# A change to a kernel

A Trainium2 kernel in raw Bass. Each change is traced through the code before it is run; then its result is given, and at the end why.

## The inputs

From the reference program:

~~~python
kernel_name = 'mk_decoder_preln_d1_seqx_r4_8a4c88'
~~~

The reference program's inputs, by name, type and shape:

~~~text
x: float32 [4, 1024, 256]
ctx_1024: float32 [4, 154, 256]
L0_attn_W_in: float32 [256, 1024]
L0_attn_conv_w: float32 [512, 4]
L0_attn_conv_b: float32 [512]
L0_attn_W_x: float32 [512, 32]
L0_attn_W_dt: float32 [512, 512]
L0_attn_b_dt: float32 [512]
L0_attn_A_log: float32 [512, 16]
L0_attn_D: float32 [512]
L0_attn_W_out: float32 [512, 256]
L0_xattn_hW: float32 [256, 256]
L0_xattn_hb: float32 [256]
L0_xattn_cW: float32 [256, 256]
L0_xattn_cb: float32 [256]
L0_xattn_qW: float32 [256, 256]
L0_xattn_qb: float32 [256]
L0_xattn_kW: float32 [256, 256]
L0_xattn_kb: float32 [256]
L0_xattn_vW: float32 [256, 256]
L0_xattn_vb: float32 [256]
L0_xattn_oW: float32 [256, 256]
L0_xattn_ob: float32 [256]
L0_ffn_norm_weight: float32 [256]
L0_ffn_gate_weight: bfloat16 [8, 256]
L0_ffn_gate_bias: bfloat16 [8]
L0_ffn_mlp1_weight: bfloat16 [8, 512, 256]
L0_ffn_mlp1_bias: bfloat16 [8, 512]
L0_ffn_mlp2_weight: bfloat16 [8, 256, 256]
L0_ffn_mlp2_bias: bfloat16 [8, 256]
~~~

## The kernel

This version passes the check below. Parts that the changes do not touch are left out, as marked.

~~~python
from contextlib import ExitStack
import concourse.bass as bass
from concourse import mybir
F32 = mybir.dt.float32
BF16 = mybir.dt.bfloat16
U32 = mybir.dt.uint32
ACT = mybir.ActivationFunctionType
ALU = mybir.AluOpType
AX_X = mybir.AxisListType.X
P = 128
HALF = 512
EPS = 1e-5
LIMIT = 7.0
ALPHA = 1.702
STEP_CAP = 30.0
def decoder_layer(nc, t, out):
    B, S, D = t["x"].shape
    DI = t["W_dt"].shape[0]
    N = t["A_log"].shape[1]
    KTAPS = t["conv_w"].shape[1]
    PAD = KTAPS - 1
    E = t["gate_wT"].shape[1]
    I = t["mlp2_wT"].shape[1]
    LK = t["ctxT"].shape[1] // B
    DK, CT, TT = D // P, DI // P, S // P
    NH = S // HALF
    TH = TT // NH
    KEYS = LK // 2
    ALLK = B * LK
    assert NH == 2 and DK == 2 and I == 2 * P and LK % 2 == 0 and KEYS <= P and E * NH == N
    bd = nc.dram_tensor("b_rows", (B * N, S), F32, kind="Internal").ap()
    combd = nc.dram_tensor("combine_rows", (B * E, S), F32, kind="Internal").ap()
# ... lines 33 to 38 stand in the diff
    with ExitStack() as ctx:
        def sb(name, shape, dt=F32):
            return ctx.enter_context(nc.sbuf_tensor(name, shape, dt))
        def sem(name):
            return ctx.enter_context(nc.semaphore(name))
        w_in = sb("w_in", [P, DK, 2 * DI])
        w_dt = sb("w_dt", [P, CT, DI])
        w_out = sb("w_out", [P, CT, D])
# ... lines 47 to 51 left out
        w2 = sb("w2", [P, E * 2 * D])
        bias1 = sb("bias1", [P, E * 4])
# ... lines 54 to 61 left out
        ident = sb("ident", [P, P])
# ... lines 63 to 66 left out
        shift = sb("shift", [P, 3])
        xt = sb("xt", [P, TT, D])
# ... lines 69 to 72 left out
        dtu = sb("dtu", [P, CT, S])
        b_bc = sb("b_bc", [P, NH, HALF])
        c_tok = sb("c_tok", [P, TT, N])
        stage = sb("stage", [P, TT, DI])
# ... lines 77 to 79 left out
        work = sb("work", [P, 10240])
        wbc = sb("wbc", [P, 2, HALF])
# ... lines 82 to 85 left out
        ssq = sb("ssq", [P, TT])
        mx = sb("mx", [P, TT])
# ... lines 88 to 99 stand in the diff
        TANH_AT = 8192
        NORM_AT = TANH_AT - 8 * TT
        stats = work[:, NORM_AT:NORM_AT + 6 * TT].rearrange("p (a n) -> p a n", n=6)
        mv = work[:, NORM_AT + 6 * TT:TANH_AT].rearrange("p (a n) -> p a n", n=2)
# ... lines 104 to 148 left out
        ps = ctx.enter_context(nc.psum_tensor("ps", [P, 8, HALF], F32))
# ... lines 150 to 156 left out
        act_scaled = sem("act_scaled")
# ... lines 158 to 160 left out
        fold_stored = sem("fold_stored")
        kv_loaded = sem("kv_loaded")
# ... lines 163 to 168 stand in the diff
        comb_stored = sem("comb_stored")
        b_loaded = [sem("b_loaded0"), sem("b_loaded1")]
        wbc_loaded = [sem("wbc_loaded0"), sem("wbc_loaded1")]
# ... lines 172 to 187 left out
        dtu_ready = [sem("dtu_ready_first"), sem("dtu_ready_last")]
        exp_ready = sem("exp_ready")
        dbu_ready = sem("dbu_ready")
        scan_done = sem("scan_done")
        hT_ready = sem("hT_ready")
        hT_used = sem("hT_used")
        p1_ready = sem("p1_ready")
        g_ready = sem("g_ready")
        l_ready = sem("l_ready")
        t_ready = sem("t_ready")
        neg_ready = sem("neg_ready")
        lin_ready = sem("lin_ready")
        u_ready = sem("u_ready")
        a_ready = sem("a_ready")
        aw_ready = sem("aw_ready")
        p2_ready = sem("p2_ready")
# ... lines 204 to 210 left out
        x16_ready = sem("x16_ready")
# ... lines 212 to 217 left out
        halves = range(NH)
        def x_jobs(tiles):
            return [("X", d, c) for d in tiles for c in halves]
        steps = [("S", d, c) for c in halves for d in range(CT)]
        BATCH = CT * NH - 3
# ... lines 223 to 257 left out
            def wait_taken(self, eng, job):
                by_dve = job in self.taken[1]
                eng.wait_ge(dve_freed if by_dve else act_freed,
                            self.before[1 + by_dve] + self.taken[by_dve].index(job) + 1)
# ... lines 262 to 279 left out
        def wait_apart(eng, sem, value):
            eng.wait_ge(sem, value)
            eng.sem_inc(passed, 1)
# ... lines 283 to 289 left out
        KCH = ALLK // 2
        assert KCH <= HALF
# ... lines 292 to 313 stand in the diff
            phases(phase_between(0))
            loop(0, None)
            with eng.Fori(1, B) as b:
# ... lines 317 to 321 left out
        def _(sp):
            def load_x(b, dst, loaded):
                for c in halves:
                    sp.dma_start(dst[:, c * TH:(c + 1) * TH, :],
                                 x_rows[bass.ds(b * S + c * HALF, HALF), :].rearrange("(a p) d -> p a d", p=P)
                                 ).then_inc(loaded[c], 16)
# ... lines 328 to 339 left out
            sp.dma_start(w1[:, :].rearrange("p (e k f) -> p e k f", e=E, k=DK),
                         t["mlp1_wT"].rearrange("e (k p) f -> p e k f", p=P)).then_inc(w_late, 16)
            sp.dma_start(bias1_raw[:, :], t["mlp1_bT"]).then_inc(w_late, 16)
            sp.dma_start(bias2_raw[32:32 + E, :], t["mlp2_b"]).then_inc(w_late, 16)
# ... lines 344 to 350 stand in the diff
                         vo_all.rearrange("p (b f) -> p b f", b=B)).then_inc(fold_stored, 16)
            sp.dma_start(k_rowd.rearrange("b (o f) -> o b f", o=1), k_row.rearrange("o (b f) -> o b f", b=B)
                         ).then_inc(fold_stored, 16)
# ... lines 354 to 359 stand in the diff
                    load_x(b, xn_a, x_in)
                if r is not None:
                    ph.wait_taken(sp, ("V", TT - 1, 0))
                    sp.dma_start(x2d[bass.ds(r * S, S), :].rearrange("(a p) d -> p a d", p=P),
                                 xt[:, :, :]).then_inc(x2_stored, 16)
                if b is not None:
# ... lines 366 to 369 left out
                    sp.dma_start(rows[0:1, 0:LK], k_rowd[bass.ds(b, 1), :]).then_inc(kv_loaded, 16)
                    ph.wait_taken(sp, ("B", 0, NH - 1))
# ... lines 372 to 380 stand in the diff
                if b is not None:
                    wait_apart(sp, b_stored, b * 16 + 16)
            def loop(b, bp):
# ... lines 384 to 394 left out
                def loads(hf, first, last):
# ... lines 396 to 409 stand in the diff
                                             ).then_inc(wbc_loaded[par], 16)
                loads(0, 0, ITS)
# ... lines 412 to 420 left out
            sp.sem_inc(out_stored, STORE_CREDIT)
            over_rows(sp, phases, loop)
            sp.wait_ge(out_stored, B * 2 * 16 + STORE_CREDIT)
# ... lines 424 to 430 stand in the diff
            pool.memset(ones, 1.0).then_inc(consts, 1)
            pool.memset(minus_half[:, :], -0.5).then_inc(consts, 1)
            pool.iota(iota[:, 0, :], [[1, E]], base=0, channel_multiplier=0,
# ... lines 434 to 438 left out
            pool.tensor_copy(ident16[:, :], ident[:, :]).then_inc(consts, 1)
            def norm_scale(n, row, c):
                tiles = slice(c * TH, (c + 1) * TH)
                pool.wait_ge(ve_ready[n], row * NH + c + 1)
                pool.tensor_tensor(rstd[:, tiles], ve[:, tiles], minus_half[:, tiles], ALU.pow
                                   ).then_inc(rstd_ready[n], 1)
            def phases(ph):
                r, b = ph.c_row, ph.a_row
                if r is not None:
                    for c in halves:
                        for d in range(CT // 2):
                            ph.wait_taken(pool, ("Y", d, c))
                            cols = slice(c * HALF, (c + 1) * HALF)
                            pool.tensor_tensor(xc[:, d, cols], xc[:, d, cols], dt[:, d, cols],
                                               ALU.mult).then_inc(gated[0], 1)
# ... lines 454 to 460 left out
                if b is not None:
                    ph.wait_mm(pool, ("T2" if r is not None else "T", DK - 1, NH - 1))
                    pool.sem_inc(passed, 1)
                    pool.memset(stage[:, :, :], 0.0).then_inc(y_zeroed, 1)
# ... lines 465 to 468 left out
                if b is not None:
                    for job in steps[0:BATCH]:
                        _, d, c = job
                        ph.wait_taken(pool, job)
                        cols = slice(c * HALF, (c + 1) * HALF)
# ... lines 474 to 507 stand in the diff
            act.sem_inc(g_ready, 1)
            act.sem_inc(l_ready, 1)
# ... lines 510 to 519 left out
            def scale_weights():
                act.wait_ge(w_early, 4 * 16)
                act.activation(a_neg[:, :], a_log, ACT.Exp).then_inc(act_scaled, 1)
                act.wait_ge(act_scaled, 1)
                act.activation(a_neg[:, :], a_neg[:, :], ACT.Copy, scale=-1.0).then_inc(act_scaled, 1)
                act.activation(w_out[:, :, :], w_out[:, :, :], ACT.Copy, scale=0.5).then_inc(act_scaled, 1)
# ... lines 526 to 551 left out
            def phases(ph):
# ... lines 553 to 639 left out
                if r is not None:
                    act.wait_ge(gap_ready, r + 1)
                    act.activation(tw[:, 1, :], tw[:, 0, :], ACT.Exp).then_inc(gap_exp, 1)
# ... lines 643 to 649 left out
                if b is not None:
                    soft_exps(range(5, BATCH))
                    soft_logs(range(BATCH))
                    soft_exps(range(BATCH, CT * NH))
                    soft_logs(range(BATCH, CT * NH))
# ... lines 655 to 715 stand in the diff
            links = {"a": 0, "c": 0}
            LINKS_A, LINKS_C = 4, 21
            def link(ph, kind, ins):
                row, per_row = (ph.a_row, LINKS_A) if kind == "a" else (ph.c_row, LINKS_C)
                n = links[kind] % per_row + 1
                links[kind] += 1
                ins.then_inc(chain[kind], 1)
# ... lines 723 to 729 stand in the diff
                tiles = range(c * TH, (c + 1) * TH)
# ... lines 731 to 740 left out
            def norm_apply(ph, n, src, dst, done, c):
                dve.wait_ge(rstd_ready[n], (ph.a_row if n == 0 else ph.c_row) * NH + c + 1)
                for a in range(c * TH, (c + 1) * TH):
                    dve.tensor_scalar(dst[:, a, :], src[:, a, :], mv[:, a, 0:1], rstd[:, a:a + 1],
                                      ALU.subtract, ALU.mult).then_inc(done, 1)
            def phases(ph):
                r, b = ph.c_row, ph.a_row
                def convolve(d):
                    ph.wait_mm(dve, ("X", d, NH - 1))
# ... lines 750 to 767 left out
                def step(i):
                    _, d, c = steps[i]
                    dve.wait_ge(soft_ready, b * CT * NH + i + 1)
                    dve.scalar_tensor_tensor(dt[:, d, c * HALF:(c + 1) * HALF], ph.bank(steps[i]),
                                             chan[:, 1, d:d + 1], soft[:, i, :],
                                             ALU.add, ALU.max).then_inc(dve_freed, 1)
# ... lines 774 to 898 left out
            def route(ph):
# ... lines 900 to 908 left out
                dve.tensor_tensor(tw[:, 0, :], m8[:, :, 1], m8[:, :, 0], ALU.subtract).then_inc(gap_ready, 1)
# ... lines 910 to 921 left out
                for n in range(2):
                    ins = dve.tensor_tensor(eq[:, n, :, :], eq[:, n, :, :],
                                            tw[:, 2 + n, :].rearrange("p (a o) -> p a o", o=1).broadcast_to([P, TT, E]),
                                            ALU.mult)
# ... lines 926 to 944 stand in the diff
                        dve.tensor_copy(mix[:, last_half], ps[:, 7, :]).then_inc(mix_taken, 1)
                    elif part == 2:
                        dve.wait_ge(mix_taken, bp * 2 + hf + 2)
                        dve.tensor_tensor(mix[:, :], mix[:, :], flat16, ALU.add).then_inc(mix_added, 1)
                    elif part == 3:
                        dve.wait_ge(mix_added, bp * 2 + hf + 1)
                        dve.tensor_tensor(flat[:, first_half], mix[:, first_half], flat[:, first_half], ALU.add)
# ... lines 952 to 1003 stand in the diff
            over_rows(dve, phases, loop)
# ... lines 1005 to 1011 stand in the diff
                for i, (what, k, c) in enumerate(fold_jobs):
                    bank = ps[:, (FOLD_BANK + i) % 8, :]
# ... lines 1014 to 1033 left out
                    for n, (left, right) in enumerate(pairs):
                        dst = bank[0:left.shape[1], 0:right.shape[1]]
                        mm = pe.matmul(dst, left, right, start=(n == 0), stop=(n == len(pairs) - 1))
                    mm.then_inc(fold_ready, 1)
            def product(bank, pairs):
                for n, (left, right) in enumerate(pairs):
                    mm = pe.matmul(bank, left, right, start=(n == 0), stop=(n == len(pairs) - 1))
                return mm
            def transposes(ph, job, src, idn):
                _, k, c = job
                ph.wait_bank(pe, job)
                for a in range(TH):
                    mm = pe.transpose(ph.bank(job)[:, a * P:(a + 1) * P], src[:, c * TH + a, k * P:(k + 1) * P],
                                      idn[:, :])
                mm.then_inc(mm_ready, 1)
            def phases(ph):
# ... lines 1050 to 1058 left out
                else:
                    ph.wait_taken(pe, ("B", 0, NH - 1) if r is None else ("CT", 0, NH - 1))
                    ph.wait_taken(pe, steps[5])
# ... lines 1062 to 1069 stand in the diff
                if job == ("Y", 2, 0):
                    pe.wait_ge(mix_taken, r * 2 + 1)
                transposes(ph, job, stage, ident)
            def job_o(ph, r, b, job):
                a = job[1]
# ... lines 1075 to 1080 stand in the diff
                                               for d in range(CT)]).then_inc(mm_ready, 1)
            def job_t(ph, r, b, job):
                pe.wait_ge(xn_a_ready, b * TT + (job[2] + 1) * TH)
                transposes(ph, job, xn_a, ident)
            def job_x(ph, r, b, job):
                _, d, c = job
# ... lines 1087 to 1104 left out
            def job_pt(ph, r, b, job):
                _, k, c = job
                pe.wait_ge(probs_ready, r * TT + (c + 1) * TH)
                ph.wait_bank(pe, job)
                for a in range(TH):
                    mm = pe.transpose(ph.bank(job)[0:KEYS, a * P:(a + 1) * P],
# ... lines 1111 to 1134 left out
            def job_c(ph, r, b, job):
# ... lines 1136 to 1138 left out
                for a in range(TT):
                    mm = pe.transpose(ph.bank(job)[:, a * 2 * N:(a + 1) * 2 * N], bc_sb[:, a * P:(a + 1) * P],
                                      ident[0:2 * N, 0:2 * N])
                mm.then_inc(mm_ready, 1)
            def job_s(ph, r, b, job):
                _, d, c = job
# ... lines 1145 to 1147 left out
            def job_n(ph, r, b, job):
                _, k, c = job
# ... lines 1150 to 1152 left out
                for a in range(TH):
                    mm = pe.transpose(bank[:, a * P:(a + 1) * P], nf[:, c * TH + a, k * P:(k + 1) * P],
                                      ident16[:, :])
                mm.then_inc(mm_ready, 1)
            def job_g(ph, r, b, job):
                pe.wait_ge(w_late, 7 * 16)
                ph.wait_bank(pe, job)
                ph.wait_taken(pe, ("N", DK - 1, NH - 1))
                for a in range(TT):
                    mm = product(ph.bank(job)[:, a * E:(a + 1) * E],
                                 [(nfT[:, k, a * P:(a + 1) * P], gate_w[:, k, :]) for k in range(DK)])
                mm.then_inc(mm_ready, 1)
            def job_ct(ph, r, b, job):
                c = job[2]
                if b is None and c == 0:
                    up_products(r, 0, 0, 0, 0)
                pe.wait_ge(comb_ready, r + 1)
                ph.wait_bank(pe, job)
# ... lines 1171 to 1181 stand in the diff
                    mm.then_inc(p1_ready, 1)
# ... lines 1183 to 1194 stand in the diff
                    for a in range(TH):
# ... lines 1196 to 1235 stand in the diff
    import numpy as np
    from concourse.bass_utils import run_bass_kernel_spmd
    v = {name: np.asarray(a) for name, a in inputs.items()}
    attn, cross, ffn = "L0_attn_", "L0_xattn_", "L0_ffn_"
    E, I2, D = v[ffn + "mlp1_weight"].shape
# ... lines 1241 to 1263 left out
~~~

## The check

Each version is built for the chip and then run in the instruction-level simulator with its race detector on. The run must end, and the outputs must be finite and agree with the reference within bounds. A version can fail by a data race, a semaphore race, a deadlock, NaN or inf, wrong values, a read of memory that it has not written, or a refusal by the build. The simulator fills memory that was never written with NaN and refuses most reads of bytes that still belong to an earlier tile. The race detector takes semaphore waits and drains, with what follows from them, as order. Queue order serves between TensorE's matmuls and transposes, except in the row-tile case below; on another engine it does not order a compute instruction's write after an earlier compute instruction's read, whatever the distance. It also counts as data races, when nothing orders them, two engines on one PSUM bank and 32-partition quadrant, reads included; two matmuls from different row tiles of one tiling mode into one bank and quadrant; and two Pool instructions in which different Q7 cores both read or both write the same 16 partitions, the cores being counted from each operand's start partition. A wait on an engine's compute instruction covers its earlier compute instructions. Most reads of SBUF or PSUM bytes last written under another tensor's name are refused, padding included.

## Change 1, to the kernel above

~~~diff
--- before.py
+++ after.py
@@ -33,6 +33,7 @@
     kqd = nc.dram_tensor("kq_rows", (B * P, DK * LK), F32, kind="Internal").ap()
     vod = nc.dram_tensor("vo_rows", (B * KEYS, 2 * D), F32, kind="Internal").ap()
     k_rowd = nc.dram_tensor("key_bias_rows", (B, LK), F32, kind="Internal").ap()
+    w_outd = nc.dram_tensor("halved_w_out", (P, CT * D), F32, kind="Internal").ap()
     x2d = nc.dram_tensor("x2_rows", (B * S, D), F32, kind="Internal").ap()
     x_rows = t["x"].rearrange("b s d -> (b s) d")
     out_rows = out.rearrange("b s d -> (b s) d")
@@ -88,12 +89,13 @@
         negm = sb("negm", [P, TT])
         rsum = sb("rsum", [P, TT])
         rinv = sb("rinv", [P, TT])
-        h = work[:, 0:4096].rearrange("p (c d t) -> p c d t", c=2, d=CT)
-        dbu = work[:, 4096:6144].rearrange("p (r t) -> p r t", r=4)
-        ex_g = work[:, 6144:7168].rearrange("p (j t) -> p j t", j=2)
-        ex_t = work[:, 7168:8192].rearrange("p (j t) -> p j t", j=2)
-        ex_l = work[:, 8192:9216].rearrange("p (j t) -> p j t", j=2)
-        ex_a = work[:, 9216:10240].rearrange("p (j t) -> p j t", j=2)
+        slots = work[:, 0:6 * S].rearrange("p (n t) -> p n t", n=6)
+        def slot(par, d):
+            return slots[:, par * 2 + d if d < 2 else 2 + d, :]
+        ex_sets = [[work[:, at + i * NH * HALF:at + (i + 1) * NH * HALF].rearrange("p (j t) -> p j t", j=2)
+                    for i in range(4)] for at in (6144, 0)]
+        decays = xt[:, :, :].rearrange("p a d -> p (a d)").rearrange("p (r t) -> p r t", r=2)
+        b_bcs = [b_bc[:, :, :].rearrange("p c t -> p (c t)"), w_out[:, :, :].rearrange("p k n -> p (k n)")]
         xp = dtu[:, :, :].rearrange("p a s -> p (a s)")[:, 0:2 * (PAD + S)].rearrange("p (r s) -> p r s", r=2)
         soft = work[:, 0:CT * NH * HALF].rearrange("p (r t) -> p r t", r=CT * NH)
         bc_sb = work[0:2 * N, 6912:6912 + S]
@@ -163,6 +165,8 @@
         pad_ready = sem("pad_ready")
         x_in = [sem("x_in0"), sem("x_in1")]
         xt_loaded = sem("xt_loaded")
+        w_out_saved = sem("w_out_saved")
+        w_out_loaded = sem("w_out_loaded")
         y_zeroed = sem("y_zeroed")
         x2_stored = sem("x2_stored")
         b_stored = sem("b_stored")
@@ -292,22 +296,18 @@
         FOLD_BANK = 4 + CT * NH
         def fold_at(job):
             return fold_jobs.index(job) + 1
-        units_row = N * NH
-        def unit(b, hf, it, par, c):
-            return b * units_row + hf * (units_row // 2) + it * 4 + par * 2 + c
         def state(b, hf, it, par):
             return b * N + hf * (N // 2) + it * 2 + par
         ITS = N // 4
-        DBU_CREDIT, SCAN_CREDIT, HT_CREDIT, AW_CREDIT, A_CREDIT, P2_CREDIT = 8, 4, 2, 4, 2, 4
-        def windows(eng, body):
+        DBU_CREDIT, SCAN_CREDIT, HT_CREDIT, HT_READY_CREDIT = 8, 4, 4, 16
+        EX_CREDIT = 2
+        def turns(eng, body):
             for hf in range(2):
                 for par in range(2):
-                    for c in range(NH):
-                        body(hf, 0, par, c, par == 0 and c == 0)
+                    body(hf, 0, par, par == 0)
                 with eng.Fori(1, ITS) as it:
                     for par in range(2):
-                        for c in range(NH):
-                            body(hf, it, par, c, False)
+                        body(hf, it, par, False)
         STORE_CREDIT = 16
         block = ctx.enter_context(nc.Block())
         def over_rows(eng, phases, loop):
@@ -344,7 +344,8 @@
             sp.dma_start(gate_w[:, :, :], t["gate_wT"].rearrange("(k p) e -> p k e", p=P)).then_inc(w_late, 16)
             sp.dma_start(gate_b[:, :, :], t["gate_b"].partition_broadcast(P)).then_inc(w_late, 16)
             sp.dma_start(norm_w[:, :], t["norm_w"].partition_broadcast(P)).then_inc(w_late, 16)
-            load_x(0, xt, [xt_loaded, xt_loaded])
+            sp.wait_ge(act_scaled, 3)
+            sp.dma_start(w_outd, w_out[:, :, :].rearrange("p k n -> p (k n)")).then_inc(w_out_saved, 16)
             sp.wait_ge(fold_kept, len(fold_jobs))
             sp.dma_start(kqd.rearrange("(b p) (k f) -> p b k f", p=P, k=DK), kq_all).then_inc(fold_stored, 16)
             sp.dma_start(vod.rearrange("(b p) f -> p b f", p=KEYS),
@@ -354,6 +355,12 @@
             sp.wait_ge(fold_stored, 3 * 16)
             def phases(ph):
                 r, b = ph.c_row, ph.a_row
+                if r is not None:
+                    wait_apart(sp, scan_done, (r + 1) * (N * CT) + SCAN_CREDIT)
+                    sp.dma_start(w_out[:, :, :].rearrange("p k n -> p (k n)"), w_outd).then_inc(w_out_loaded, 16)
+                    load_x(r, xt, [xt_loaded, xt_loaded])
+                else:
+                    sp.wait_ge(w_out_saved, 16)
                 if r is not None and b is not None:
                     ph.wait_mm(sp, ("Y", CT - 1, NH - 1))
                     sp.sem_inc(passed, 1)
@@ -372,9 +379,6 @@
                     sp.dma_start(bd[bass.ds(b * N, N), :], bc_sb[0:N, :]).then_inc(b_stored, 16)
                 if r is not None:
                     wait_apart(sp, x2_stored, r * 16 + 16)
-                    wait_apart(sp, x16_ready, r * TT + TT)
-                    if b is not None:
-                        load_x(b, xt, [xt_loaded, xt_loaded])
                     ph.wait_taken(sp, ("CT", 0, NH - 1))
                     sp.dma_start(combd[bass.ds(r * E, E), :], rows[32:32 + E, :]).then_inc(comb_stored, 16)
                     wait_apart(sp, comb_stored, r * 16 + 16)
@@ -396,14 +400,12 @@
                     with sp.Fori(first, last) as it:
                         for par in range(2):
                             if b is not None:
-                                for c in halves:
-                                    wait_apart(sp, dbu_ready, unit(b, hf, it, par, c) * CT + CT)
-                                    sp.dma_start(b_bc[:, c:c + 1, :],
-                                                 bd[bass.ds(state(b, hf, it, par), 1),
-                                                    c * HALF:(c + 1) * HALF].partition_broadcast(P)
-                                                 ).then_inc(b_loaded[c], 16)
+                                wait_apart(sp, dbu_ready, state(b, hf, it, par) * CT + CT)
+                                sp.dma_start(b_bcs[par].rearrange("p (o t) -> p o t", o=1),
+                                             bd[bass.ds(state(b, hf, it, par), 1), :].partition_broadcast(P)
+                                             ).then_inc(b_loaded[par], 16)
                             if bp is not None:
-                                wait_apart(sp, aw_ready, state(bp, hf, it, par) * 2 + 2)
+                                wait_apart(sp, aw_ready, state(bp, hf, it, par) - 1 + EX_CREDIT)
                                 sp.dma_start(wbc[:, par:par + 1, :],
                                              combd[bass.ds(bp * E + it * 2 + par, 1),
                                                    hf * HALF:(hf + 1) * HALF].partition_broadcast(P)
@@ -424,7 +426,7 @@
         @block.gpsimd
         def _(pool):
             pool.sem_inc(dbu_ready, DBU_CREDIT)
-            pool.sem_inc(aw_ready, AW_CREDIT)
+            pool.sem_inc(aw_ready, EX_CREDIT)
             for i, value in enumerate((-LIMIT, ALPHA / 2 * LIMIT, 2 * LIMIT)):
                 pool.memset(shift[:, i:i + 1], value).then_inc(shift_set, 1)
             pool.memset(ident[:, :], 0.0).then_inc(consts, 1)
@@ -474,34 +476,29 @@
                         pool.tensor_tensor(dtu[:, d, cols], dt[:, d, cols], xc[:, d, cols],
                                            ALU.mult).then_inc(dtu_ready[0], 1)
             def loop(b, bp):
-                def weigh(hf, it, par, c):
-                    s = unit(bp, hf, it, par, c)
-                    if c == 0:
-                        pool.wait_ge(wbc_loaded[1 - par], (bp * 2 * ITS + hf * ITS + it) * 16 + 16 * par)
-                    wait_apart(pool, p2_ready, s - 3 + P2_CREDIT)
-                    pool.wait_ge(a_ready, s - 1 + A_CREDIT)
-                    pool.tensor_tensor(ex_a[:, c, :], ex_l[:, c, :], wbc[:, 1 - par, :],
+                def weigh(hf, it, par):
+                    ex_a = ex_sets[1 - par if b is None else 0][3]
+                    pool.wait_ge(wbc_loaded[1 - par], (bp * 2 * ITS + hf * ITS + it) * 16 + 16 * par)
+                    pool.wait_ge(a_ready, state(bp, hf, it, par) + EX_CREDIT)
+                    pool.tensor_tensor(ex_a, ex_a, wbc[:, 1 - par:2 - par, :].broadcast_to([P, 2, HALF]),
                                        ALU.mult).then_inc(aw_ready, 1)
-                def body(hf, it, par, c, first):
+                def body(hf, it, par, first):
                     if b is not None:
-                        pool.wait_ge(b_loaded[c], state(b, hf, it, par) * 16 + 16)
-                        pool.wait_ge(dtu_ready[0], b * BATCH + BATCH)
-                        if c == 1:
+                        w = state(b, hf, it, par)
+                        pool.wait_ge(b_loaded[par], (b * 2 * ITS + hf * ITS + it) * 16 + 16)
+                        if hf == 0 and first:
+                            pool.wait_ge(dtu_ready[0], b * BATCH + BATCH)
                             pool.wait_ge(dtu_ready[1], (b + 1) * (CT * NH - BATCH))
-                        for d in range(CT):
-                            pool.wait_ge(scan_done, unit(b, hf, it, par, c) * CT + d + 1)
-                            pool.tensor_tensor(dbu[:, d, :], dtu[:, d, c * HALF:(c + 1) * HALF],
-                                               b_bc[:, c, :], ALU.mult).then_inc(dbu_ready, 1)
-                            if d == 0 and bp is not None and started[0] >= 2:
-                                weigh(hf, it, par, c)
-                    elif started[0] >= 2:
-                        weigh(hf, it, par, c)
-                    started[0] += 1
-                started = [0]
-                windows(pool, body)
+                    for d in range(CT):
+                        if d == 2 and bp is not None and not (hf == 0 and first):
+                            weigh(hf, it, par)
+                        if b is not None:
+                            pool.wait_ge(hT_ready, (w + (-1 if d < 2 else 0)) * TT + HT_READY_CREDIT)
+                            pool.tensor_tensor(slot(par, d), dtu[:, d, :], b_bcs[par], ALU.mult
+                                               ).then_inc(dbu_ready, 1)
+                turns(pool, body)
                 if bp is not None:
-                    for c in range(NH):
-                        weigh(1, ITS, 0, c)
+                    weigh(1, ITS, 0)
             over_rows(pool, phases, loop)
         @block.scalar
         def _(act):
@@ -655,61 +652,61 @@
                 if b is None:
                     ph.wait_all_taken(act)
                 else:
-                    ph.wait_taken(act, steps[CT - 1])
+                    ph.wait_taken(act, steps[-1])
+                    if r is not None:
+                        wait_apart(act, x2_stored, b * 16)
+                        wait_apart(act, x16_ready, b * TT)
             def loop(b, bp):
                 if bp is not None:
                     act.wait_ge(shift_set, 3)
                     act.wait_ge(dve_scaled, 5)
-                def body(hf, it, par, c):
+                back = 1 if b is not None else 2
+                def body(hf, it, par):
                     def decay(d):
-                        wait_apart(act, scan_done, unit(b, hf, it, par, c) * CT + d + 3)
-                        act.activation(ps[:, d % 2, :], dt[:, d, c * HALF:(c + 1) * HALF], ACT.Exp,
+                        wait_apart(act, scan_done, state(b, hf, it, par) * CT + d - 1 + SCAN_CREDIT)
+                        act.activation(decays[:, d % 2, :], dt[:, d, :], ACT.Exp,
                                        scale=a_neg[:, bass.ds(it * 2 + (d * N + hf * (N // 2) + par), 1)]
                                        ).then_inc(exp_ready, 1)
-                    def gate_in():
-                        wait_apart(act, a_ready, s - 1 + A_CREDIT)
-                        wait_apart(act, p1_ready, s * 2 + 1)
-                        act.activation(ex_g[:, c, :], ps[:, 4, :], ACT.Relu, scale=-1.0,
-                                       bias=bias1[:, bass.ds(col, 1)]).then_inc(g_ready, 1)
-                    def linear_in():
-                        wait_apart(act, aw_ready, s - 1 + AW_CREDIT)
-                        wait_apart(act, p1_ready, s * 2 + 2)
-                        act.activation(ex_l[:, c, :], ps[:, 5, :], ACT.Relu, scale=-1.0,
-                                       bias=bias1[:, bass.ds(col + 2, 1)]).then_inc(l_ready, 1)
-                    def gate_tanh_():
-                        wait_apart(act, g_ready, s + 2)
-                        act.activation(ex_t[:, c, :], ex_g[:, c, :], ACT.Tanh, scale=-ALPHA / 2,
-                                       bias=shift[:, 1:2]).then_inc(t_ready, 1)
-                    def negated():
-                        wait_apart(act, t_ready, s + 1)
-                        act.activation(ex_g[:, c, :], ex_g[:, c, :], ACT.Identity, bias=shift[:, 0:1]
-                                       ).then_inc(neg_ready, 1)
-                    def linear():
-                        wait_apart(act, l_ready, s + 2)
-                        act.activation(ex_l[:, c, :], ex_l[:, c, :], ACT.Relu, scale=-1.0,
-                                       bias=shift[:, 2:3]).then_inc(lin_ready, 1)
-                    if bp is not None:
-                        s = unit(bp, hf, it, par, c)
-                        col = it * 8 + (par * 4 + c)
-                    expert = (gate_in, linear_in, gate_tanh_, negated, linear) if bp is not None else ()
+                    def gate_in(j):
+                        if j == 0:
+                            wait_apart(act, u_ready, s + 1 - back + EX_CREDIT)
+                        wait_apart(act, p1_ready, s * 4 + (j * 2 + 1))
+                        act.activation(ex_g[:, j, :], ps[:, 4, :], ACT.Relu, scale=-1.0,
+                                       bias=bias1[:, bass.ds(col + j, 1)]).then_inc(g_ready, 1)
+                    def linear_in(j):
+                        if j == 0:
+                            wait_apart(act, a_ready, s + 1 - back + EX_CREDIT)
+                        wait_apart(act, p1_ready, s * 4 + (j * 2 + 2))
+                        act.activation(ex_l[:, j, :], ps[:, 5, :], ACT.Relu, scale=-1.0,
+                                       bias=bias1[:, bass.ds(col + (2 + j), 1)]).then_inc(l_ready, 1)
                     if b is not None:
                         decay(0)
                         decay(1)
-                    for step in expert[0:1]:
-                        step()
+                    if bp is not None:
+                        ex_g, ex_t, ex_l, _ = ex_sets[par if b is None else 0]
+                        s = state(bp, hf, it, par)
+                        col = it * 8 + par * 4
+                        for j in range(2):
+                            gate_in(j)
+                            linear_in(j)
+                        wait_apart(act, g_ready, s * 2 + 3)
+                        act.activation(ex_t, ex_g, ACT.Tanh, scale=-ALPHA / 2, bias=shift[:, 1:2]
+                                       ).then_inc(t_ready, 1)
+                    if bp is not None and b is not None:
+                        wait_apart(act, t_ready, s + 1)
+                        act.activation(ex_g, ex_g, ACT.Identity, bias=shift[:, 0:1]).then_inc(neg_ready, 1)
                     if b is not None:
                         decay(2)
-                    for step in expert[1:3]:
-                        step()
+                    if bp is not None and b is not None:
+                        wait_apart(act, l_ready, s * 2 + 3)
+                        act.activation(ex_l, ex_l, ACT.Relu, scale=-1.0, bias=shift[:, 2:3]
+                                       ).then_inc(lin_ready, 1)
                     if b is not None:
                         decay(3)
-                        for step in expert[3:5]:
-                            step()
                 with act.Fori(0, 2) as hf:
                     for it in range(ITS):
                         for par in range(2):
-                            for c in halves:
-                                body(hf, it, par, c)
+                            body(hf, it, par)
             over_rows(act, phases, loop)
         @block.vector
         def _(dve):
@@ -723,7 +720,8 @@
                 wait_apart(dve, chain[kind], row * per_row + n)
             dve.sem_inc(scan_done, SCAN_CREDIT)
             dve.sem_inc(hT_used, HT_CREDIT)
-            dve.sem_inc(a_ready, A_CREDIT)
+            dve.sem_inc(a_ready, EX_CREDIT)
+            dve.sem_inc(u_ready, EX_CREDIT)
             dve.sem_inc(mix_taken, 1)
             def norm_stats(ph, n, src, c):
                 kind, row = ("a", ph.a_row) if n == 0 else ("c", ph.c_row)
@@ -926,19 +924,19 @@
                 link(ph, "c", ins)
                 dve.tensor_tensor(comb[:, :, :], eq[:, 0, :, :], eq[:, 1, :, :], ALU.add).then_inc(comb_ready, 1)
             def loop(b, bp):
-                def accumulate(hf, it, par, c, a):
-                    u = unit(b, hf, it, par, c) - 1
-                    ta = (1 - c) * TH + a
-                    n = it * 2 + (hf * (N // 2) + par - (1 if c == 0 else 0))
-                    dve.wait_ge(hT_ready, u * TH + a + 1)
-                    dve.scalar_tensor_tensor(stage[:, ta, :], ps[:, 2 + a % 2, :], c_tok[:, ta, bass.ds(n, 1)],
-                                             stage[:, ta, :], ALU.mult, ALU.add).then_inc(hT_used, 1)
+                back = 1 if b is not None else 2
+                def accumulate(hf, it, par, a):
+                    w = state(b, hf, it, par) - 1
+                    n = it * 2 + (hf * (N // 2) + par - 1)
+                    dve.wait_ge(hT_ready, w * TT + (a + 1 + HT_READY_CREDIT))
+                    dve.scalar_tensor_tensor(stage[:, a, :], ps[:, a % 4, :], c_tok[:, a, bass.ds(n, 1)],
+                                             stage[:, a, :], ALU.mult, ALU.add).then_inc(hT_used, 1)
                 def finalize(hf, part):
                     flat16 = xc16[:, hf * TH:(hf + 1) * TH, :].rearrange("p a d -> p (a d)")
                     flat = res[:, :, :].rearrange("p a d -> p (a d)")
                     first_half, last_half = slice(0, HALF), slice(HALF, 2 * HALF)
                     if part == 0:
-                        dve.wait_ge(p2_ready, unit(bp, hf, ITS - 1, 1, 1) + 1 + P2_CREDIT)
+                        dve.wait_ge(p2_ready, state(bp, hf, ITS - 1, 1) + 1 + EX_CREDIT)
                         dve.wait_ge(res_loaded, (bp * 2 + hf) * 16 + 16)
                         dve.tensor_copy(mix[:, first_half], ps[:, 6, :])
                     elif part == 1:
@@ -952,52 +950,66 @@
                     else:
                         dve.tensor_tensor(flat[:, last_half], mix[:, last_half], flat[:, last_half], ALU.add
                                           ).then_inc(out_ready, 1)
-                def body(hf, it, par, c, first):
+                def body(hf, it, par, first):
                     if b is not None:
-                        u = unit(b, hf, it, par, c)
+                        w = state(b, hf, it, par)
                     if bp is not None:
-                        s = unit(bp, hf, it, par, c)
-                    if hf == 1 and b is None and isinstance(it, int) and (par, c) == (0, 1):
-                        finalize(0, 0)
-                        finalize(0, 1)
-                    for d in range(CT):
-                        if b is not None:
-                            dve.wait_ge(exp_ready, u * CT + d + 1)
-                            dve.wait_ge(dbu_ready, u * CT + d + 1 + DBU_CREDIT)
-                            start = 0.0 if c == 0 else h[:, 0, d, HALF - 1:HALF]
-                            dve.tensor_tensor_scan(h[:, c, d, :], ps[:, d % 2, :], dbu[:, d, :], start,
-                                                   ALU.mult, ALU.add).then_inc(scan_done, 1)
-                        if bp is not None and d == CT - 1:
-                            if b is None:
-                                wait_apart(dve, t_ready, s + 1)
-                                dve.tensor_scalar(ex_g[:, c, :], ex_g[:, c, :], LIMIT, None, ALU.subtract
-                                                  ).then_inc(neg_ready, 1)
-                                dve.wait_ge(l_ready, s + 2)
-                                dve.tensor_scalar(ex_l[:, c, :], ex_l[:, c, :], 2 * LIMIT, -1.0, ALU.min, ALU.mult
-                                                  ).then_inc(lin_ready, 1)
-                            wait_apart(dve, neg_ready, s + 1)
-                            dve.scalar_tensor_tensor(ex_t[:, c, :], ex_t[:, c, :], 1.0, ex_g[:, c, :],
-                                                     ALU.add, ALU.mult).then_inc(u_ready, 1)
-                        if b is not None and not (hf == 0 and first):
-                            accumulate(hf, it, par, c, d)
-                            if d and bp is not None and hf == 1 and isinstance(it, int) and (par, c) == (0, 1):
-                                finalize(0, d + 1)
+                        s = state(bp, hf, it, par)
+                        ex_g, ex_t, ex_l, ex_a = ex_sets[par if b is None else 0]
+                    second = hf == 1 and isinstance(it, int) and par == 1
+                    running = b is not None and not (hf == 0 and first)
+                    def scan(d):
+                        dve.wait_ge(exp_ready, w * CT + d + 1)
+                        dve.wait_ge(dbu_ready, w * CT + d + 1 + DBU_CREDIT)
+                        dve.tensor_tensor_scan(slot(par, d), decays[:, d % 2, :], slot(par, d), 0.0,
+                                               ALU.mult, ALU.add).then_inc(scan_done, 1)
+                    if b is not None:
+                        scan(0)
+                    if running:
+                        for a in range(4):
+                            accumulate(hf, it, par, a)
+                            if bp is not None and second and a < 3:
+                                finalize(0, 2 + a)
+                    if b is not None:
+                        scan(1)
                     if bp is not None:
+                        if b is None:
+                            if second:
+                                finalize(0, 0)
+                                finalize(0, 1)
+                            wait_apart(dve, t_ready, s + 1)
+                            dve.tensor_scalar(ex_g, ex_g, LIMIT, None, ALU.subtract).then_inc(neg_ready, 1)
+                            dve.wait_ge(l_ready, s * 2 + 3)
+                            dve.tensor_scalar(ex_l, ex_l, 2 * LIMIT, -1.0, ALU.min, ALU.mult).then_inc(lin_ready, 1)
+                        wait_apart(dve, neg_ready, s + 1)
+                        dve.scalar_tensor_tensor(ex_t, ex_t, 1.0, ex_g, ALU.add, ALU.mult).then_inc(u_ready, 1)
+                    if running:
+                        accumulate(hf, it, par, 4)
+                    if b is not None:
+                        scan(2)
+                    if running:
+                        accumulate(hf, it, par, 5)
+                        accumulate(hf, it, par, 6)
+                    if b is not None:
+                        scan(3)
+                    if running:
+                        accumulate(hf, it, par, 7)
+                    if bp is not None:
+                        wait_apart(dve, p2_ready, s + 1 - back + EX_CREDIT)
                         wait_apart(dve, lin_ready, s + 1)
-                        dve.wait_ge(u_ready, s + 1)
-                        dve.scalar_tensor_tensor(ex_l[:, c, :], ex_l[:, c, :],
-                                                 1.0 - LIMIT if b is not None else 1.0 + LIMIT, ex_t[:, c, :],
+                        dve.wait_ge(u_ready, s + 1 + EX_CREDIT)
+                        dve.scalar_tensor_tensor(ex_a, ex_l, 1.0 - LIMIT if b is not None else 1.0 + LIMIT, ex_t,
                                                  ALU.add, ALU.mult).then_inc(a_ready, 1)
                         if hf == 1 and b is not None and first:
                             finalize(0, 0)
                             finalize(0, 1)
-                        elif hf == 1 and b is None and isinstance(it, int) and (par, c) == (0, 1):
+                        elif b is None and second:
                             for part in range(2, 5):
                                 finalize(0, part)
-                windows(dve, body)
-                if b is not None:
-                    for a in range(TH):
-                        accumulate(1, ITS, 0, 0, a)
+                turns(dve, body)
+                if b is not None:
+                    for a in range(TT):
+                        accumulate(1, ITS, 0, a)
                 if bp is not None:
                     for part in range(5):
                         finalize(1, part)
@@ -1005,7 +1017,8 @@
             assert links == {"a": LINKS_A * 2, "c": LINKS_C * 2}
         @block.tensor
         def _(pe):
-            pe.sem_inc(p2_ready, P2_CREDIT)
+            pe.sem_inc(p2_ready, EX_CREDIT)
+            pe.sem_inc(hT_ready, HT_READY_CREDIT)
             def fold(ph):
                 pe.wait_ge(w_fold, (FOLD_LOADS + 1) * 16)
                 pe.wait_ge(consts, 6)
@@ -1062,8 +1075,8 @@
             def job_z(ph, r, b, job):
                 _, d, c = job
                 ph.wait_bank(pe, job)
-                if (d, c) == (2, 0):
-                    pe.wait_ge(hT_used, unit(r, 1, ITS - 1, 1, 1) * TH + TH + HT_CREDIT)
+                if c == 0:
+                    pe.wait_ge(hT_used, r * (N * TT) + (N * TT - CT + d + 1 + HT_CREDIT))
                 product(ph.bank(job), [(w_in[:, k, DI + d * P:DI + (d + 1) * P], xnT[:, k, c * HALF:(c + 1) * HALF])
                                        for k in range(DK)]).then_inc(mm_ready, 1)
             def job_y(ph, r, b, job):
@@ -1075,6 +1088,7 @@
                 ph.wait_bank(pe, job)
                 if a == 0:
                     pe.wait_ge(act_scaled, 3)
+                pe.wait_ge(w_out_loaded, r * 16 + 16)
                 for count in gated:
                     pe.wait_ge(count, r * CT + (a // TH + 1) * (CT // 2))
                 product(ph.bank(job)[:, 0:D], [(xc[:, d, a * P:(a + 1) * P], w_out[:, d, :])
@@ -1171,11 +1185,11 @@
                 for a in range(TH):
                     mm = pe.transpose(ph.bank(job)[0:E, a * P:(a + 1) * P], comb[:, c * TH + a, :], ident[:, :])
                 mm.then_inc(mm_ready, 1)
-            def up_products(bp, hf, it, par, c):
-                s = unit(bp, hf, it, par, c)
-                wcol = (it * 2 + par) * (DK * 2 * I) + c * P
+            def up_products(bp, hf, it, par, j):
+                n = state(bp, hf, it, par) * 2 + j
+                wcol = (it * 2 + par) * (DK * 2 * I) + j * P
                 for g, taken in ((0, g_ready), (1, l_ready)):
-                    pe.wait_ge(taken, s + 1)
+                    pe.wait_ge(taken, n + 1)
                     for k in range(DK):
                         mm = pe.matmul(ps[:, 4 + g, :], w1[:, bass.ds(wcol + (k * 2 * I + g * I), P)],
                                        nfT[:, k, hf * HALF:(hf + 1) * HALF], start=(k == 0), stop=(k == DK - 1))
@@ -1183,12 +1197,13 @@
             def loop(b, bp):
                 if bp is not None:
                     pe.wait_ge(dve_scaled, 5)
-                def transpose_states(u, c, tiles):
+                def transpose_states(w, par, tiles):
+                    pe.wait_ge(scan_done, w * CT + CT + SCAN_CREDIT)
                     for a in tiles:
-                        pe.wait_ge(hT_used, u * TH + a + 1)
+                        pe.wait_ge(hT_used, w * TT + (a + 1))
                         for d in range(CT):
-                            mm = pe.transpose(ps[:, 2 + a % 2, d * P:(d + 1) * P],
-                                              h[:, c, d, a * P:(a + 1) * P], ident[:, :])
+                            mm = pe.transpose(ps[:, a % 4, d * P:(d + 1) * P],
+                                              slot(par, d)[:, a * P:(a + 1) * P], ident[:, :])
                         mm.then_inc(hT_ready, 1)
                 def bias_product(hf):
                     pe.wait_ge(mix_taken, bp * 2 + hf + 1)
@@ -1196,40 +1211,43 @@
                         tok = slice((hf * TH + a) * P, (hf * TH + a + 1) * P)
                         pe.matmul(ps[:, 6 + a // 2, (a % 2) * D:(a % 2 + 1) * D], rows[32:32 + E, tok],
                                   bias2[32:32 + E, :], start=(a % 2 == 0), stop=True, skip_group_check=True)
-                def down_product(s, c, col):
-                    pe.wait_ge(aw_ready, s + 1 + AW_CREDIT)
-                    for a in range(TH):
-                        mm = pe.matmul(ps[:, 6 + a // 2, (a % 2) * D:(a % 2 + 1) * D],
-                                       ex_a[:, c, a * P:(a + 1) * P], w2[:, bass.ds(col, D)],
-                                       start=False, stop=True, skip_group_check=True)
+                def down_products(s, par, col):
+                    pe.wait_ge(aw_ready, s + 1 + EX_CREDIT)
+                    ex_a = ex_sets[par if b is None else 0][3]
+                    for j in range(2):
+                        for a in range(TH):
+                            mm = pe.matmul(ps[:, 6 + a // 2, (a % 2) * D:(a % 2 + 1) * D],
+                                           ex_a[:, j, a * P:(a + 1) * P], w2[:, bass.ds(col + j * D, D)],
+                                           start=False, stop=True, skip_group_check=True)
                     mm.then_inc(p2_ready, 1)
-                def body(hf, it, par, c, first):
+                lag = 1 if b is not None else 2
+                def body(hf, it, par, first):
+                    running = b is not None and not (hf == 0 and first)
+                    early = b is None and hf == 0 and first
+                    if bp is not None and not early:
+                        up_products(bp, hf, it, par, 0)
+                    if running:
+                        transpose_states(state(b, hf, it, par) - 1, 1 - par, range(4))
                     if bp is not None:
-                        s = unit(bp, hf, it, par, c)
-                        if not (b is None and hf == 0 and first):
-                            up_products(bp, hf, it, par, c)
+                        up_products(bp, hf, it, par, 1)
+                    if running:
+                        transpose_states(state(b, hf, it, par) - 1, 1 - par, range(4, TT))
                     if bp is not None:
-                        lag = 1 if b is not None else 2
-                        place = par * NH + c - lag
-                        if isinstance(it, int) and place == 0:
+                        s = state(bp, hf, it, par)
+                        if b is not None and isinstance(it, int) and par == lag:
                             bias_product(hf)
-                    if b is not None and not (hf == 0 and first):
-                        transpose_states(unit(b, hf, it, par, c) - 1, 1 - c, range(2, TH))
-                    if bp is not None:
-                        if not isinstance(it, int) or place >= 0:
-                            down_product(s - lag, (c - lag) % NH, it * (4 * D) + place * D)
+                        if not isinstance(it, int) or par >= lag:
+                            down_products(s - lag, (par - lag) % 2, it * (4 * D) + (par - lag) * 2 * D)
                         elif hf == 1:
-                            down_product(s - lag, (c - lag) % NH, (2 * E + place) * D)
-                    if b is not None:
-                        u = unit(b, hf, it, par, c)
-                        pe.wait_ge(scan_done, u * CT + CT + SCAN_CREDIT)
-                        transpose_states(u, c, range(2))
-                windows(pe, body)
-                if b is not None:
-                    transpose_states(unit(b, 1, ITS - 1, 1, 1), 1, range(2, TH))
+                            down_products(s - lag, (par - lag) % 2, (E + par - lag) * 2 * D)
+                        if b is None and isinstance(it, int) and par == 1:
+                            bias_product(hf)
+                turns(pe, body)
+                if b is not None:
+                    transpose_states(state(b, 1, ITS - 1, 1), 1, range(TT))
                 if bp is not None:
-                    for c in range(1 if b is not None else 0, NH):
-                        down_product(unit(bp, 1, ITS - 1, 1, c), c, (2 * E - NH + c) * D)
+                    for back in range(lag, 0, -1):
+                        down_products(state(bp, 1, ITS - 1, 1) + 1 - back, (2 - back) % 2, (E - back) * 2 * D)
             over_rows(pe, phases, loop)
 def kernel(**inputs):
     import concourse.bacc as bacc
~~~

### Trace

1. Hunks in order.
 - DRAM `w_outd` is added.
 - `h`, `dbu` and `ex_*` become `slots` (work 0..6144), `ex_sets` (bases 6144 and 0), `decays` (over `xt`) and `b_bcs` (`b_bc`, `w_out`).
 - Semaphores `w_out_saved` and `w_out_loaded` are added.
 - `unit`/`windows` become `state`/`turns`, with new credits.
 - SP saves and restores `w_out`, and moves the `xt` load into the C phase.
 - SP loop: one B-row load per state, and a new `wbc` wait.
 - Pool: `slot` products and `weigh`.
 - ACT: end-of-phase waits, decays to SBUF, and a reordered expert chain.
 - DVE: in-place scans, accumulate over 8 tiles, `ex_a`.
 - PE: transposes over banks 0-3, `job_z`, `w_out_loaded`, up and down products.

2. Shapes. S=1024, TT=8 and D=256, and CT=4 fits `b_bcs`. `decays` holds 8·256 = 2·1024. `w_out` holds 4·256 = 1024, one B row. Six slots end at 6144; set 0 ends at 10240; set 1 covers 0..4096 and is used only when `b is None`. All views fit.

3. Is `w_out` safe as a B buffer? SP stores it after `act_scaled` 3 and waits for `w_out_saved` in the first phase. In each C phase it waits `scan_done` (r+1)·N·CT+4, so every scan, and hence every Pool read of the B row, is done before the restore. `job_o` waits `w_out_loaded` r·16+16. The next loop's overwrite follows SP's wait for ("V", TT-1, 0) and `x2_stored`, which come after the O products. Closed.

4. Is `xt` safe for decays? SP's `load_x(r, ...)` follows the same `scan_done` wait. ACT adds `x2_stored` b·16 and `x16_ready` b·TT before the next decays. `decay(d)` needs actual scans of w·4+d-1; its slot was last read by scan number w·4+d-2, so the count fits.

5. B rows. Load w waits dbu actual (w-1)·4, so states through w-2, the last users of that parity, are done. `b_loaded[par]` gains 2·ITS per row, which Pool's `(b * 2 * ITS + hf * ITS + it) * 16 + 16` matches.

6. Slots. For d<2 Pool waits hT actual (w-1)·8: states through w-2 transposed. For d≥2 it waits w·8: state w-1 transposed. Each transpose waits for the scans, so both readers are covered. Do the first slots of a row overwrite `soft` (0..4096)? Pool first waits `dtu_ready[0]` and `dtu_ready[1]`, which cover all eight steps. Closed.

7. Cycle check on a middle trip. DVE scans 0, then accumulates tiles 0-3 of w-1. That frees banks 0-3 for PE tiles 4-7, which lets Pool make d=2, which scan 2 needs. PE's `up_products(..., 1)` between the transposes needs only `gate_in(0)`/`linear_in(0)`, which ACT issues after `decay(1)`, needing scan 3 of w-1. `weigh(s-1)` needs a(s-1), the end of the preceding DVE body. No cycle.

8. PSUM counts. Tile a in bank a%4 waits hT_used w·8+a+1 with credit 4, so tile a-4 has been read. `job_z` for d=0..3 waits until tiles 4..7 of the last state are consumed; d=3 gives N·TT. The job-to-bank map is left out.

9. Experts, `b` present. `gate_in(0)` needs u of s-1 and `linear_in(0)` needs a of s-1, both before Tanh writes `ex_t`. DVE writes `ex_a` after p2 of s-1. p1 counts are 4s+2j+1 and +2, matching two increments per n=2s+j. With `b is None`, lag 2 and two sets agree; the first hf=1 columns (E+par-2)·2D are the last two experts. `bias_product` follows the last hf=0 down products and the `mix_taken` wait.

10. What else lives where `ex_sets[0]` is written? `bc_sb = work[0:2 * N, 6912:6912 + S]` spans columns 6912..7936. SP reads it by DMA: `sp.dma_start(bd[...], bc_sb[0:N, :]).then_inc(b_stored, 16)`. Set 0 puts `ex_g[:, 0]` at 6144..6656, `ex_g[:, 1]` at 6656..7168 and `ex_t` at 7168..8192. So `gate_in(1)` and Tanh overwrite bytes which that DMA reads.

11. What ordered these before? In the first unit only `gate_in` c=0 (6144..6656, clear of `bc_sb`) came before `decay(2)`. The old `decay(2)` waited scan_done u·4+5, less credit 4: scan 0 of this row. That scan needs dbu, which needs `b_loaded`, whose DMA SP issues only after `wait_apart(sp, b_stored, ...)`. Tanh and the c=1 unit came after it, so the old kernel was ordered.

12. What orders them now? First trip of a row b≥1, w=bN: `decay(0)` needs 4w-1 scans and `decay(1)` needs 4w, both met by the previous row. Then `gate_in(0)`, `linear_in(0)`, `gate_in(1)`, `linear_in(1)` and Tanh all precede `decay(2)`, the first instruction needing a scan of this row. `gate_in(1)` waits only p1_ready s·4+3; PE's product waits g_ready and l_ready from ACT.

13. Does another path reach `b_stored`? After issuing the `bd` DMA, SP waits `x2_stored`, CT taken, `comb_stored`, and `b_stored` last; the loop loads follow only then. ACT's new `x2_stored` wait covers an earlier DMA, not this one. The Trainium skill's DMA page says completion is not FIFO per issuing engine and that the full semaphore count is the ordering available. u_ready and a_ready at first need only the previous row's counts. Parts of the ACT, PE and DVE phases are left out; no printed line there waits on `b_stored`.

14. Remaining places. `wbc` reuse waits for `weigh` of s-2; its load counts match for both parities. The Pool broadcast of `wbc` and the in-place scan use SBUF operands on engines that may access SBUF.

15. Weighing. Buffers, counts and progress close. The open place is ACT's write of `ex_g[:, 1, :]`, and then `ex_t`, against the DMA read of `bc_sb` in the first trip of row 1: the pipeline change moved these writes ahead of the `decay(2)` wait that had ordered them. The detector judges by order, not timing, so a data race is the forecast, unless an unprinted wait supplies the order.

Verdict before the run: it fails with a data race (chance of passing: 23 in 100).

### Result

The version failed with a data race.

~~~text
RaceCondition: Single-core race (core 0)
WRITE(work) without proper synchronization with prior op READ(work) that updates b_stored to 32, but this WRITE only waited on b_stored >= 16. The prior op is SDMA packets on HWDGE queue of SP (qSPDynamicHW) engines 0,1,2,3,4,5,6,7,8,9,10,11,12,13,14,15 (#51 on engine 0).
Prior Instruction I-264 :  SP DMACopy out=[dt.float32@b_rows_set:R[SP_tmp_262][[1024, 16], [1, 1024]], R64[SP_bcreg1_lo:SP_bcreg1_hi]] in=[dt.float32@work_set+6912:[[10240, 16], [1, 1024]], R64[SP_bcreg1_lo:SP_bcreg1_hi]] queue=qSPDynamicHW mode=Copy oob_is_err=True cce_op=AluOpType.bypass single_packet=False ant_dge_precooked=True  update:S[b_stored]+=16
Current Instruction I-2148 : ACT Activation out=[dt.float32@work_set+6656:[[10240, 128], [1, 512]]] in=[dt.float32@ps_set+2048:[[4096, 128], [1, 512]], dt.float32@bias1_set+1:[[32, 128], [1, 1]], -1, 0] func=ActivationFunctionType.Relu  update:S[g_ready]++1
~~~

## Trying a fix

Steps 10 to 13 found this: `gate_in(1)` is I-2148, writing work+6656..7168 in row 1 before `decay(2)`. It holds only `b_stored` 16 from row 0, while I-264 reads `bc_sb` at +6912 and completes at 32. ACT needs `b * 16 + 16` before the experts.

~~~diff
--- before.py
+++ after.py
@@ -657,4 +657,5 @@
                         wait_apart(act, x2_stored, b * 16)
                         wait_apart(act, x16_ready, b * TT)
+                        wait_apart(act, b_stored, b * 16 + 16)
             def loop(b, bp):
                 if bp is not None:
~~~

For b = 1 the wait asks for 32, so both `gate_in(1)` and Tanh follow the DMA's read. SP issues that DMA before its own late waits and needs only phase work, so no cycle shows. The next increment follows SP's own wait for this count, which keeps the semaphore safe. The risk is a second fault that this race hid, in the last row's two expert sets or in unprinted phase lines. Chance of passing: 77 in 100.

The patched version passed the check.

The run confirms that the added wait closes the race; the patched version was not run on a chip. The patch cures the fault and keeps the whole change. The wait stands before the loop, so ACT now also holds `decay(0)` and `decay(1)`, which do not touch `bc_sb`, until the store has completed. Before that store SP needs more than phase work: it also waits through `scan_done` for all scans of the row before, and those do not need the new wait. What else it waits for is partly in left-out lines, and the pass shows that no cycle stands. No second fault showed.

## Why change 1 failed

The deciding rule is the Trainium skill's DMA rule: the full semaphore count shows that a DMA has finished, its read included, and an earlier DMA's count, here 16, does not. In the kernel before the change, `decay(2)` supplied that order. It waited for a scan of the current row, which needed a Pool product and a B load that SP issued only after its own full wait.

A chip has the same unordered overwrite and could store expert values as B rows; how often is not run.

The trace in hindsight. The forecast of a data race was right. Steps 10 to 12 decided it and hold: the shared columns, the old order through `decay(2)`, and the expert writes that now precede it.

Step 13 left a doubt, since parts of the ACT, PE and DVE phases are not printed. The message settles it: no left-out line gave ACT the current row's count. Step 8 rested on a left-out job-to-bank map. The patched version's pass leaves no complaint there, or about `w_out`, the slots or the decays. Tanh's write of `ex_t` is likely a second instance, which the message does not name; the wait covers it too.

To carry over. When a change reorders an engine's instructions around a wait, list the scratch views that share the moved writes' bytes, and check that each of those writes is ordered after the full count of any DMA that reads the bytes, through a wait of its own engine or a chain through another engine's wait. In a loop, the count must be the one that the latest such DMA before the write reaches, here the current row's.
